# Third evacuation buffer for the first 32 fold tiles, and a shifted schedule for landing the folded matrices

A Trainium2 kernel in raw Bass, reviewed for correctness before it was run.

## The reference

~~~python
import numpy as np
import jax
import jax.numpy as jnp
def _softmax(x, axis=-1):
    return jax.nn.softmax(x, axis=axis)
def _gelu(x):
    return jax.nn.gelu(x, approximate=True)
def _silu(x):
    return jax.nn.silu(x)
def _sigmoid(x):
    return jax.nn.sigmoid(x)
def _layernorm(x, axis=-1, eps=1e-05):
    m = jnp.mean(x, axis=axis, keepdims=True)
    v = jnp.var(x, axis=axis, keepdims=True)
    return (x - m) / jnp.sqrt(v + eps)
def _scatter_add(tgt, idx, src, axis=0):
    return tgt.at[idx].add(src)
def _segment_sum(src, seg, n):
    return jax.ops.segment_sum(src, seg, n)
kernel_name = 'mk_xattn_ffn_d1_seqx_r2_da9967'
def setup_inputs(seed: int=0):
    np.random.seed(seed)
    _w = jnp.asarray
    def _rec_inputs():
        import jax
        import jax.numpy as jnp
        _rk = jax.random.key(seed)
        x = 0.0002279 + 0.9999 * jax.random.normal(jax.random.fold_in(_rk, 1), (16, 1024, 512), jnp.float32)
        _lenS = 1024 - jax.random.randint(jax.random.fold_in(_rk, 7), (16,), 0, max(1, 1024 // 4) + 1, jnp.int32)
        _lenS2 = 64 - jax.random.randint(jax.random.fold_in(_rk, 8), (16,), 0, max(1, 64 // 4) + 1, jnp.int32)
        _ctx_1024P = jax.random.normal(jax.random.fold_in(_rk, 11), (16, 16, 512), jnp.float32)
        _ctx_1024c = jax.random.dirichlet(jax.random.fold_in(_rk, 511), 0.3 * jnp.ones((16,), jnp.float32), (16, 64))
        _ctx_1024t = jnp.einsum('bsk,bkd->bsd', _ctx_1024c, _ctx_1024P)
        _ctx_1024t = _ctx_1024t * jax.lax.rsqrt(jnp.mean(jnp.square(_ctx_1024t)) + 1e-12) * 0.953939
        ctx_1024 = -0.000392918 + 0.999932 * (_ctx_1024t + 0.3 * jax.random.normal(jax.random.fold_in(_rk, 611), (16, 64, 512), jnp.float32))
        fside_Bx16_0 = 0.119436 + 0.907674 * jax.random.normal(jax.random.fold_in(_rk, 12), (16, 16), jnp.float32)
        return (x, ctx_1024, fside_Bx16_0)
    x, ctx_1024, fside_Bx16_0 = _rec_inputs()
    def _L0_xattn_setup():
        import jax, jax.numpy as jnp
        import numpy as np
        DIM = 512
        HEADS = 16
        DIM_HEAD = 64
        INNER = HEADS * DIM_HEAD
        EPS = 1e-05
        def layernorm(x, w, b):
            mu = jnp.mean(x, axis=-1, keepdims=True)
            var = jnp.mean(jnp.square(x - mu), axis=-1, keepdims=True)
            return (x - mu) * jax.lax.rsqrt(var + EPS) * w + b
        key = jax.random.key(seed)
        ks = jax.random.split(key, 9)
        b, n1, n2 = (4, 2048, 128)
        x = jax.random.normal(ks[0], (b, n1, DIM), dtype=jnp.float32)
        latents = jax.random.normal(ks[1], (b, n2, DIM), dtype=jnp.float32)
        shift = jax.random.normal(ks[2], (b, HEADS), dtype=jnp.float32)
        scale = jax.random.normal(ks[3], (b, HEADS), dtype=jnp.float32)
        s = 1.0 / np.sqrt(DIM)
        Wq = jax.random.normal(ks[4], (DIM, INNER), dtype=jnp.float32) * s
        Wkv = jax.random.normal(ks[5], (DIM, 2 * INNER), dtype=jnp.float32) * s
        Wout = jax.random.normal(ks[6], (INNER, DIM), dtype=jnp.float32) * (1.0 / np.sqrt(INNER))
        ln1_w = jnp.ones((DIM,), jnp.float32)
        ln1_b = jnp.zeros((DIM,), jnp.float32)
        ln2_w = jnp.ones((DIM,), jnp.float32)
        ln2_b = jnp.zeros((DIM,), jnp.float32)
        return {'x': x, 'latents': latents, 'shift': shift, 'scale': scale, 'ln1_w': ln1_w, 'ln1_b': ln1_b, 'ln2_w': ln2_w, 'ln2_b': ln2_b, 'Wq': Wq, 'Wkv': Wkv, 'Wout': Wout}
    _L0_xattn_all = _L0_xattn_setup()
    _L0_xattn_in = {k: v for k, v in _L0_xattn_all.items() if k in ('ln1_w', 'ln1_b', 'ln2_w', 'ln2_b', 'Wq', 'Wkv', 'Wout')}
    del _L0_xattn_all
    def _L0_ffn_setup():
        import jax, jax.numpy as jnp
        import numpy as np
        D_MODEL = 512
        key = jax.random.key(seed)
        k_x, k_w, k_a1, k_a2 = jax.random.split(key, 4)
        x = jax.random.normal(k_x, (4, 1024, D_MODEL), dtype=jnp.float32)
        weight = jax.random.normal(k_w, (D_MODEL, D_MODEL), dtype=jnp.float32) * 0.02
        aux_weight1 = jax.random.normal(k_a1, (D_MODEL, D_MODEL), dtype=jnp.float32) * 0.02
        aux_weight2 = jax.random.normal(k_a2, (D_MODEL, D_MODEL), dtype=jnp.float32) * 0.02
        bias = jnp.zeros((D_MODEL,), dtype=jnp.float32)
        return {'x': x, 'weight': weight, 'aux_weight1': aux_weight1, 'aux_weight2': aux_weight2, 'bias': bias}
    _L0_ffn_all = _L0_ffn_setup()
    _L0_ffn_in = {k: v for k, v in _L0_ffn_all.items() if k in ('weight', 'aux_weight1', 'aux_weight2', 'bias')}
    del _L0_ffn_all
    return {'x': x, 'ctx_1024': ctx_1024, 'fside_Bx16_0': fside_Bx16_0, 'L0_xattn_ln1_w': _L0_xattn_in['ln1_w'], 'L0_xattn_ln1_b': _L0_xattn_in['ln1_b'], 'L0_xattn_ln2_w': _L0_xattn_in['ln2_w'], 'L0_xattn_ln2_b': _L0_xattn_in['ln2_b'], 'L0_xattn_Wq': _L0_xattn_in['Wq'], 'L0_xattn_Wkv': _L0_xattn_in['Wkv'], 'L0_xattn_Wout': _L0_xattn_in['Wout'], 'L0_ffn_weight': _L0_ffn_in['weight'], 'L0_ffn_aux_weight1': _L0_ffn_in['aux_weight1'], 'L0_ffn_aux_weight2': _L0_ffn_in['aux_weight2'], 'L0_ffn_bias': _L0_ffn_in['bias']}
def reference(x, ctx_1024, fside_Bx16_0, L0_xattn_ln1_w, L0_xattn_ln1_b, L0_xattn_ln2_w, L0_xattn_ln2_b, L0_xattn_Wq, L0_xattn_Wkv, L0_xattn_Wout, L0_ffn_weight, L0_ffn_aux_weight1, L0_ffn_aux_weight2, L0_ffn_bias):
    import jax
    import jax.numpy as jnp
    def _L0_xattn_ref(x, latents, shift, scale, ln1_w, ln1_b, ln2_w, ln2_b, Wq, Wkv, Wout):
        import jax, jax.numpy as jnp
        import numpy as np
        DIM = 512
        HEADS = 16
        DIM_HEAD = 64
        INNER = HEADS * DIM_HEAD
        EPS = 1e-05
        def layernorm(x, w, b):
            mu = jnp.mean(x, axis=-1, keepdims=True)
            var = jnp.mean(jnp.square(x - mu), axis=-1, keepdims=True)
            return (x - mu) * jax.lax.rsqrt(var + EPS) * w + b
        b = x.shape[0]
        xn = layernorm(x, ln1_w, ln1_b)
        ln = layernorm(latents, ln2_w, ln2_b)
        q = ln @ Wq
        kv = xn @ Wkv
        k, v = jnp.split(kv, 2, axis=-1)
        q = q.reshape(b, -1, HEADS, DIM_HEAD)
        k = k.reshape(b, -1, HEADS, DIM_HEAD)
        v = v.reshape(b, -1, HEADS, DIM_HEAD)
        q = q * (1.0 + scale[:, None, :, None]) + shift[:, None, :, None]
        attn_scale = DIM_HEAD ** (-0.5)
        qk = jnp.einsum('bihd,bjhd->bhij', q.astype(jnp.float32), k.astype(jnp.float32)) * attn_scale
        attn = jax.nn.softmax(qk, axis=-1).astype(v.dtype)
        out = jnp.einsum('bhij,bjhd->bihd', attn, v)
        out = out.reshape(b, -1, INNER)
        return out @ Wout
    def _L0_ffn_ref(x, weight, aux_weight1, aux_weight2, bias):
        import jax, jax.numpy as jnp
        import numpy as np
        D_MODEL = 512
        h = jnp.einsum('btc,cd->btd', x, weight)
        h = jnp.einsum('btc,cd->btd', h, aux_weight1)
        h = jnp.einsum('btc,cd->btd', h, aux_weight2)
        return jnp.tanh(h + bias)
    x = x + _L0_xattn_ref(ctx_1024, _layernorm(x, axis=-1), fside_Bx16_0, fside_Bx16_0, L0_xattn_ln1_w, L0_xattn_ln1_b, L0_xattn_ln2_w, L0_xattn_ln2_b, L0_xattn_Wq, L0_xattn_Wkv, L0_xattn_Wout)
    x = x + _L0_ffn_ref(_layernorm(x, axis=-1), L0_ffn_weight, L0_ffn_aux_weight1, L0_ffn_aux_weight2, L0_ffn_bias)
    return x
_drawn_inputs = setup_inputs
def setup_inputs(seed=0):
    import zlib
    import numpy as np
    out = dict(_drawn_inputs(seed))
    spreads = {'L0_xattn_ln1_w': (1.0, 0.2),
     'L0_xattn_ln1_b': (0.0, 0.1),
     'L0_xattn_ln2_w': (1.0, 0.2),
     'L0_xattn_ln2_b': (0.0, 0.1),
     'L0_ffn_bias': (0.0, 0.1)}
    factors = {}
    for name, (base, spread) in spreads.items():
        noise = np.random.default_rng([zlib.crc32(name.encode()), seed]).standard_normal(out[name].shape)
        drawn = base * np.exp(spread * noise) if base else spread * noise
        out[name] = jnp.asarray(drawn.astype(out[name].dtype))
    for name, factor in factors.items():
        out[name] = (out[name] * factor).astype(out[name].dtype)
    return out
~~~

## The kernel before

This version passed the check below.

Parts that the change does not touch are left out, as marked.

~~~python
from contextlib import ExitStack
import numpy as np
import concourse.bass as bass
from concourse import mybir
F32 = mybir.dt.float32
F32R = mybir.dt.float32r
ALU = mybir.AluOpType
ACT = mybir.ActivationFunctionType
AX_XY = mybir.AxisListType.XY
P = 128
BANK = 512
EPS = 1e-5
B, ROWS, D = 16, 1024, 512
CTX, H, DH = 64, 16, 64
INNER = H * DH
PAIRS = H // 2
DC = D // P
TPB = ROWS // P
T = B * TPB
RING = 8
SCALE = DH ** -0.5
assert DH == CTX == P // 2 and D == BANK and INNER == 2 * BANK and TPB == 8 == RING
def build(nc, x, x_turned, ctx_rows, fs_cols, ln1_w, ln1_b, ln2_w, ln2_b, wqT, wkv, wout, ffn_wT, aux1T, aux2,
          ffn_bias, ident_in, out):
    p_scratch = nc.dram_tensor("p_scratch", (2, P, INNER), F32, kind="Internal").ap()
    bias_scratch = nc.dram_tensor("bias_scratch", (B, INNER), F32, kind="Internal").ap()
    x2_scratch = nc.dram_tensor("x2_scratch", (2, P, D), F32, kind="Internal").ap()
    m_scratch = nc.dram_tensor("m_scratch", (B, DC, 2, P, BANK), F32, kind="Internal").ap()
    wst_scratch = nc.dram_tensor("wst_scratch", (PAIRS * DC, P, 2, P), F32, kind="Internal").ap()
    kv_scratch = nc.dram_tensor("kv_scratch", (2, PAIRS, P, B, CTX), F32, kind="Internal").ap()
# ... lines 31 to 33 left out
    with ExitStack() as ctx:
        def sb(name, cols, dt=F32):
            return ctx.enter_context(nc.sbuf_tensor(name, [P, cols], dt))
        def sem(name):
            return ctx.enter_context(nc.semaphore(name))
# ... lines 39 to 45 left out
        wst = [sb(f"wst{i}", 2 * P, F32R) for i in range(2)]
        evac = sb("evac", BANK)
        xT_hi, xT_lo = sb("xT_hi", D, F32R), sb("xT_lo", D, F32R)
        x2T_hi, x2T_lo = sb("x2T_hi", D, F32R), sb("x2T_lo", D, F32R)
        with nc.sbuf_tensor("stage_more", [P, 4 * D], F32) as stage_more:
            pass
        pT_hi, pT_lo = sb("pT_hi", INNER, F32R), sb("pT_lo", INNER, F32R)
        with nc.sbuf_tensor("bdk", [P, 8 * D], F32R) as bdk:
            pass
        k_raw, k_parts = sb("k_raw", BANK), sb("k_parts", 2 * BANK, F32R)
        k_hi, k_lo = k_parts[:, 0:BANK], k_parts[:, BANK:2 * BANK]
        land = sb("land", BANK)
# ... lines 58 to 68 left out
        def carve():
            at = [0]
            def take(cols):
                at[0] += cols
                assert at[0] <= 16 * D
                return area[:, at[0] - cols:at[0]]
            return take
        take = carve()
        stage = [take(2 * D) for _ in range(3)]
# ... lines 78 to 80 left out
        bq, bn1, mv1, minus_mean = (take(n) for n in (PAIRS, 6, 2, 12))
        ident, fs, F_fac, U_fac = (evac[:, i * P:(i + 1) * P] for i in range(4))
        k0_raw = stage[2]
        ku, bias_out = ctx_in[0:2], (ln2_b_row, ln1_b_row, ln2_w_row)
# ... lines 85 to 88 left out
        S = [take(INNER) for _ in range(2)]
# ... lines 90 to 92 left out
        banks = [ctx.enter_context(nc.psum_tensor(f"bank{i}", [P, BANK], F32)) for i in range(8)]
        S_ps = banks[0:2]
        tile_ps, junk_ps, O_ps, F_ps = banks[4:8]
        first_fold_ps, fold_ps = [banks[i] for i in (2, 3, 7)], banks[0:4]
        kb_ps = banks[0:2]
        m0_ps = [banks[i] for i in (2, 3, 4, 6)]
        def at_least(eng, s, n):
            if not isinstance(n, int) or n > 0:
                eng.wait_ge(s, n)
        def passes(eng, ps, pairs, wait_lo=None, last=True):
            n = 0
            for sh, _, mh, ml in pairs:
# ... lines 105 to 109 left out
            for k, (_, sl, mh, _) in enumerate(pairs):
                mm = eng.matmul(ps, sl, mh, start=False, stop=(k == len(pairs) - 1))
            return mm
        RING_W = 5
        m1_raw = [stage_more[:, i * BANK:(i + 1) * BANK] for i in range(4)] + xr[2:4] + [S[0][:, i * BANK:(i + 1) * BANK] for i in range(2)]
# ... lines 115 to 118 left out
        WQ, WO = pairs_of(wqT), pairs_of(wout)
        chunks = []
        for g in range(2):
            chunks += [(A1[g], M0_hi, M0_lo, g * 1024, None), (A2[g], M1_hi, M1_lo, g * 1024, None)]
        chunks += [(W[g], M0_hi, M0_lo, 2048 + g * 1024, None) for g in range(2)]
        chunks += [(wk_v[1, k], Wo_hi, Wo_lo, k * 1024, None) for k in range(4)]
        WK_FIRST = len(chunks)
        chunks += [(wk_v[0, k], M0_hi, M0_lo, k * 1024, "w3") for k in range(4)]
        WQ_FIRST = len(chunks)
        chunks += [(WQ[g], M1_hi, M1_lo, g * 1024, "w3") for g in range(4)]
        chunks += [(WO[g], Wo_hi, Wo_lo, g * 1024, "k") for g in range(4)]
        CHUNKS = len(chunks)
        turn_bank, prod_ps = banks[0:4], banks[4:8]
        CTX_TILES = B * CTX // P
# ... lines 133 to 158 left out
        CENTERED = {c: n for n, c in enumerate((4, 5, *range(WQ_FIRST, WQ_FIRST + 4)))}
# ... lines 160 to 168 left out
        def evacuated(step, i):
            if step == "turn":
                cut = lambda y: y.rearrange("p (k r) -> p k r", k=DC)
                return [cut(y[:, :])[:, :, i * P:(i + 1) * P] for y in (N_hi, N_lo)] + [cut(turn_bank[i % 4][:])]
            hi, lo, col = (M1_hi, M1_lo, 2048) if step == "a12" else (W3_hi, W3_lo, 0)
            return [y[:, col + i * D:col + (i + 1) * D] for y in (hi, lo)] + [prod_ps[i][:]]
        sems_of = {"a12": s_a12, "w3": s_w3, "turn": s_turn}
        ctx_t = ctx_rows.rearrange("(n p) d -> n p d", p=P)
# ... lines 177 to 332 left out
        def setup_dve(dve):
# ... lines 334 to 338 left out
            for step, i in steps:
                if step == "stats":
# ... lines 341 to 345 left out
                    dve.wait_ge(s_cag, i + 1)
                    dve.tensor_scalar(var1[:], mv1[:, 1:2], EPS, None, ALU.add).then_inc(s_cv, 1)
                if step == "norm":
                    z = ctx_in[i % 3]
# ... lines 350 to 427 left out
        def setup_pe(pe):
            for step, i in pe_steps:
# ... lines 430 to 478 left out
                                                   for k in range(DC)]).then_inc(s_kv, 1)
                if step == "kb":
                    bias_sums(pe, i)
        two = lambda name: [sem(f"{name}{i}") for i in range(2)]
        s_xin = [sem(f"s_xin{i}") for i in range(RING)]
        s_xout = [sem(f"s_xout{i}") for i in range(RING)]
        s_kin, s_vin = sem("s_kin"), sem("s_vin")
        s_xsum1, s_mean1, s_sq1, s_var1, s_rs1 = (sem(n) for n in ("s_xsum1", "s_mean1", "s_sq1", "s_var1", "s_rs1"))
        s_xsum2, s_mean2, s_sq2, s_var2, s_rs2 = (sem(n) for n in ("s_xsum2", "s_mean2", "s_sq2", "s_var2", "s_rs2"))
        s_x2w, s_x2r, s_x2t = sem("s_x2w"), sem("s_x2r"), sem("s_x2t")
        s_xT, s_xT1 = sem("s_xT"), sem("s_xT1")
        s_xTh, s_xTl = sem("s_xTh"), sem("s_xTl")
        s_x2Th, s_x2Tl = sem("s_x2Th"), sem("s_x2Tl")
        s_sc, s_sb, s_mx, s_sub, s_ex = two("s_sc"), two("s_sb"), two("s_mx"), two("s_sub"), two("s_ex")
        s_sum, s_inv, s_p = two("s_sum"), two("s_inv"), two("s_p")
        s_pw, s_pr = two("s_pw"), sem("s_pr")
        s_pt, s_pTh, s_pTl = two("s_pt"), two("s_pTh"), two("s_pTl")
        s_o, s_x2, s_f, s_fb, s_th, s_y = (sem(n) for n in ("s_o", "s_x2", "s_f", "s_fb", "s_th", "s_y"))
        s_m, s_mh, s_ml = (sem(n) for n in ("s_m", "s_mh", "s_ml"))
        s_m1r = two("s_m1r")
        s_m1w = sem("s_m1w")
        s_k0in, s_k0h, s_k0l, s_wstw = (sem(n) for n in ("s_k0in", "s_k0h", "s_k0l", "s_wstw"))
        s_wst, s_tw_half = [sem(f"s_wst{i}") for i in range(4)], two("s_tw_half")
        s_mt, s_tsum, s_tev, s_tw = sem("s_mt"), sem("s_tsum"), sem("s_tev"), sem("s_tw")
        s_land, s_lh, s_ll = sem("s_land"), sem("s_lh"), sem("s_ll")
        s_n, s_nh, s_nl = sem("s_n"), sem("s_nh"), sem("s_nl")
        s_bin = sem("s_bin")
        s_x2a, s_x2n = sem("s_x2a"), sem("s_x2n")
        s_fl, s_fbl, s_thl, s_last = (sem(n) for n in ("s_fl", "s_fbl", "s_thl", "s_last"))
        s_yl, s_bnl, s_rsl = two("s_yl"), sem("s_bnl"), sem("s_rsl")
        s_kh, s_kl = sem("s_kh"), sem("s_kl")
        s_vh, s_vp = sem("s_vh"), sem("s_vp")
        J2 = CTX // 2
        heads = lambda a: a.rearrange("p (h s k j) -> p h k s j", h=2, s=2, j=J2)
        half_of = lambda a, q: a[:, q * BANK:(q + 1) * BANK]
        H2 = H // 2
        def diag(bd, part, half):
            blocks = bd[half * DH:(half + 1) * DH, :].rearrange("p (q c) -> p q c", c=2 * P)
            return blocks[:, :, part * P + half * CTX:part * P + (half + 1) * CTX]
        def bd_cols(bd, p, part, n=1):
            return bd[:, (2 * p + part) * P:(2 * p + part + n) * P]
        def dense(y, half):
            return y[half * DH:(half + 1) * DH, :].rearrange("p (q j) -> p q j", j=CTX)
        def load_x(sp, u, r):
            at_least(sp, s_xout[r], 16 * (u // RING))
# ... lines 524 to 532 left out
        def xT_in(u):
            return S[1][:, 0:D] if u == 1 else xT
        def load_bias(sp, b):
            at_least(sp, s_sb[1], 8 * b)
# ... lines 537 to 542 left out
        def v_raw(b):
            return land[:] if b else hid
        def load_v(sp, b):
            at_least(sp, s_ll, min(8 * b + 1, T - TPB) if b else 0)
# ... lines 547 to 553 left out
        def k0_diag(part, half):
            blocks = bdk[half * DH:(half + 1) * DH, part * 2048:(part + 1) * 2048].rearrange("p (n c) -> p n c", c=P)
            return blocks[:, :, half * CTX:(half + 1) * CTX]
        def k0_dense(half):
            return k0_raw[half * DH:(half + 1) * DH, :].rearrange("p (n j) -> p n j", j=CTX)
        def v_prepare_act(act, b):
            act.wait_ge(s_vin, 16 * b + 16)
# ... lines 561 to 568 left out
        def m_ps(c, b):
            return m0_ps[c % 4][:].rearrange("p (i b a j) -> p i b a j", i=2, b=2, j=J2)[:, :, b]
        def m1_part(c):
            return m1_raw[c // 2][:, (c % 2) * 2 * P:(c % 2 + 1) * 2 * P]
        def m_part(y, c, dt=F32R):
            dc, g = m_where(c)
            cols = half_of(y[:, dc * INNER:(dc + 1) * INNER].bitcast(dt), g // 2)
            return cols.rearrange("p (a k j) -> p k a j", a=4, j=J2)[:, 2 * (g % 2):2 * (g % 2) + 2]
        def m_bank_read(pe, c):
            pe.wait_ge(s_ml, c + 1)
# ... lines 579 to 630 left out
        GROUPS = ((2, 2), (4, 4), (8, 4), (12, 4))
        tile_at = {}
        for m in range(TPB):
            for i, place in enumerate("ABCD"):
                tile_at[2 + m, place] = 4 * m + i
        for m in range(2 * TPB):
            tile_at[TPB + 2 + m, "C"], tile_at[TPB + 2 + m, "D"] = 32 + 2 * m, 32 + 2 * m + 1
        for m in range(8 * TPB):
            tile_at[3 * TPB + 2 + m, "C"] = 64 + m
        TILES = 4 * 32
        assert sorted(tile_at.values()) == list(range(TILES))
        def first_of_pair(t):
            return [tile_at[t, place] // 4 for place in "AC" if tile_at.get((t, place), 1) % 4 == 0]
        wst_bufs = [wst[0][:], wst[1][:], k_hi[:, 2 * P:4 * P], k_lo[:, 2 * P:4 * P]]
        def wst_at(n):
            return (n % 4, n // 4) if n < 32 else (n % 2, 8 + (n - 32) // 2)
        def load_wst(sp, n):
            if n < TILES:
                at_least(sp, s_mt, n - 3 if n < 34 else n - 1)
                i, _ = wst_at(n)
                sp.dma_start(wst_bufs[i].bitcast(F32).rearrange("p (h d) -> p h d", h=2), wst_scratch[n % 32]).then_inc(s_wst[i], 16)
        def load_k(sp, kp):
            if kp < TILES // 4:
                b0, nb = GROUPS[kp // 8]
                at_least(sp, s_kl, kp)
                for half in range(2):
                    sp.dma_start(k_raw[half * DH:(half + 1) * DH, 0:2 * nb * CTX].rearrange("e (h c) -> e h c", h=2),
                                 kv_scratch[0, kp % 8, :, b0:b0 + nb, :].rearrange("(h e) b j -> e h (b j)", h=2)).then_inc(s_kin, 16)
        def k_split_hi(act, kp):
            cols = slice(0, 2 * GROUPS[kp // 8][1] * CTX)
            act.wait_ge(s_kin, 32 * kp + 32)
            at_least(act, s_mt, 4 * kp)
            act.copy(k_hi[:, cols], k_raw[:, cols]).then_inc(s_kh, 1)
        def k_split_lo(eng, kp):
            cols = slice(0, 2 * GROUPS[kp // 8][1] * CTX)
            eng.wait_ge(s_kh, kp + 1)
            eng.tensor_tensor(k_lo[:, cols], k_raw[:, cols], k_hi[:, cols].bitcast(F32), ALU.subtract).then_inc(s_kl, 1)
        def tile_bufs(n):
            nb = GROUPS[n // 32][1]
            at = (n % 2) * 2 * P if nb == 2 else 0
            return nb, tile_ps[:], evac[:, at:at + nb * P]
        def tile_pe(pe, n):
            nb, ps, _ = tile_bufs(n)
            i, before = wst_at(n)
            pe.wait_ge(s_wst[i], 16 * before + 16)
            pe.wait_ge(s_kl, n // 4 + 1)
            if n <= 32:
                at_least(pe, s_tsum, n)
            else:
                pe.wait_ge(s_tev, n)
            for h in range(2):
                own = slice(h * nb * CTX, (h + 1) * nb * CTX)
                st = wst_bufs[i][:, h * P:(h + 1) * P]
                if nb == 2:
                    both = k_parts[:].rearrange("p (s c) -> p s c", s=2)[:, :, own]
                    mm = pe.matmul(half_of_tile(h), st, both, start=True, stop=True)
                else:
                    pe.matmul(ps[:, own], st, k_hi[:, own], start=True, stop=False)
                    mm = pe.matmul(ps[:, own], st, k_lo[:, own], start=False, stop=True)
            mm.then_inc(s_mt, 1)
        def half_of_tile(h):
            return tile_ps[:, h * 2 * P:(h + 1) * 2 * P].rearrange("p (s c) -> p s c", s=2)
        def tile_sum(dve, n):
            _, ps, buf = tile_bufs(n)
            dve.wait_ge(s_tev, n + 1)
            whole = buf.rearrange("p (b h j) -> p h b j", b=2, h=2)
            dve.tensor_tensor(whole, part_of_tile(0), whole, ALU.add).then_inc(s_tsum, 1)
        def part_of_tile(s):
            return tile_ps[:].rearrange("p (h s b j) -> p s h b j", h=2, s=2, b=2)[:, s]
        def tile_evacuate(act, n):
            nb, ps, buf = tile_bufs(n)
            act.wait_ge(s_mt, n + 1)
            if n == 0:
                act.wait_ge(s_kvo, 4 * PAIRS)
            if nb == 2:
                at_least(act, s_tw_half[n % 2], 16 * (n // 2))
            elif n == 32:
                for q in s_tw_half:
                    act.wait_ge(q, 16 * 16)
            else:
                act.wait_ge(s_tw, 16 * (n - 32))
            act.copy(buf.rearrange("p (b h j) -> p h b j", b=nb, h=2),
                     part_of_tile(1) if nb == 2 else ps.rearrange("p (h b j) -> p h b j", h=2, b=nb)).then_inc(s_tev, 1)
        def tile_store(sp, n):
            nb, _, buf = tile_bufs(n)
            b0, p, dc = GROUPS[n // 32][0], n % 32 // 4, n % 4
            if nb == 2:
                sp.wait_ge(s_tsum, n + 1)
            else:
                sp.wait_ge(s_tev, n + 1)
            sp.dma_start(m_scratch[b0:b0 + nb, dc, p // 4, :, (p % 4) * P:(p % 4 + 1) * P].rearrange("b d c -> d b c"),
                         buf.rearrange("p (b c) -> p b c", b=nb)).then_inc(s_tw_half[n % 2] if nb == 2 else s_tw, 16)
        def landed_in(t):
            if t < TPB:
                return t - 1 if t else None
            return t if t < T - TPB else None
        def load_land(sp, l):
            b, j = l // 8, l % 8
            at_least(sp, s_ll, l)
            if b and j == 1:
                sp.wait_ge(s_vp, b + 1)
            if j == 0:
                if b == 0:
                    sp.wait_ge(s_m1w, 16 * 8)
            if j % 4 == 0:
                stored = 16 * (j // 4 + 1)
                if b + 1 == 2:
                    for q in s_tw_half:
                        sp.wait_ge(q, 16 * stored // 2)
                if b + 1 in (4, 8, 12):
                    sp.wait_ge(s_tw, 16 * (32 * ((b + 1) // 4 - 1) + stored))
            sp.dma_start(land[:], m_scratch[b + 1, j % 4, j // 4]).then_inc(s_land, 16)
        def m_land(y, l):
            b, j = l // 8, l % 8
            return half_of(y[(b + 1) % 2][:, (j % 4) * INNER:(j % 4 + 1) * INNER], j // 4).rearrange("p (a k j) -> p a k j", a=4, k=4)
        land_raw = land[:].rearrange("p (k a j) -> p a k j", a=4, k=4)
        def land_hi(act, l):
            b = l // 8
            act.wait_ge(s_land, 16 * l + 16)
            at_least(act, s_sc[1], 8 * b)
            if l == 0:
                act.wait_ge(s_m, 16)
                act.wait_ge(s_wstw, 16 * 16)
            act.copy(m_land(M_hi, l), land_raw).then_inc(s_lh, 1)
        def land_lo(eng, l):
            eng.wait_ge(s_lh, l + 1)
            eng.tensor_tensor(m_land(M_lo, l), land_raw, m_land(M_hi, l).bitcast(F32), ALU.subtract).then_inc(s_ll, 1)
        def fold_banks(b8):
            return fold_ps if b8 else first_fold_ps
        def fold_n_pe(pe, b8, ps, free):
            pe.wait_ge(s_vp, b8 // 8 + 1)
# ... lines 762 to 811 left out
        LAST = T - 1
        ident2, x2_apart, hid_last = evac[:, 0:P], p_moved[:, 0:D], xT
        F_last = (F_ps, O_ps)
        bn_last, mv_last = row_inv[0][:, 0:6], row_inv[0][:, 6:8]
        last_half = lambda a, h: a[:, h * (D // 2):(h + 1) * (D // 2)]
        def x2T_of(u):
            return (xT_hi, xT_lo) if u == LAST - 1 else (x2T_hi, x2T_lo)
        def F_of(u):
            return S_ps[0] if u == LAST - 1 else F_ps
        def tile_of(u):
            return 0 <= u < T
        def scores_pe(pe, t, q):
            M_hi_now, M_lo_now = M_hi[t // TPB % 2], M_lo[t // TPB % 2]
# ... lines 825 to 828 left out
            passes(pe, S_ps[q][:], [(st(xT_hi, k), st(xT_lo, k), mo(M_hi_now, k), mo(M_lo_now, k)) for k in range(DC)],
                   (lambda: pe.wait_ge(s_xTl, t + 1)) if q == 0 else None).then_inc(s_sc[q], 1)
        def slot_sp(sp, t, m):
            def store(place, u=t):
                if (u, place) in tile_at:
                    tile_store(sp, tile_at[u, place])
            def next_wst(place, u=t):
                if (u, place) in tile_at:
                    n = tile_at[u, place]
                    if n < 30:
                        load_wst(sp, n + 4)
                    elif n >= 32:
                        load_wst(sp, n + 2)
            def write_p(q):
                sp.wait_ge(s_p[q], t + 1)
                sp.dma_start(p_scratch[t % 2].rearrange("p (a q c) -> q p a c", a=4, q=2)[q],
                             half_of(S[t % 2], q).rearrange("p (a c) -> p a c", a=4)).then_inc(s_pw[q], 16)
            if 1 < t < T - 1:
                load_xT(sp, t + 1)
            next_wst("D", t - 1)
            if t + 2 < T:
                load_x(sp, t + 2, (t + 2) % RING)
            if t == 0:
                load_xT(sp, 2)
            if tile_of(t - 1):
                u = t - 1
                for q in range(2):
                    sp.wait_ge(s_pw[q], 16 * u + 16)
                at_least(sp, s_pt[1], u)
                for a in range(4):
                    src = p_scratch[u % 2].rearrange("(g r) (a w) -> a r g w", g=4, a=4)[a]
                    sp.dma_start(p_moved[a * J2:(a + 1) * J2, :].rearrange("p (g w) -> p g w", g=4), src).then_inc(s_pr, 16)
            if t == TPB:
                load_land(sp, t)
            store("D", t - 1)
            if t == T - TPB:
                sp.wait_ge(s_tw, 16 * (TILES - 32))
                sp.dma_start(ident2, ident_in).then_inc(s_ident, 16)
            if tile_of(t - 3) and t - 3 < LAST:
                u = t - 3
                sp.wait_ge(s_x2w, 16 * u + 16)
                at_least(sp, s_x2t, u)
                for a in range(4):
                    src = x2_scratch[u % 2].rearrange("(g r) (a c) -> a r g c", g=4, a=4)[a]
                    dst = x2_moved[a * J2:(a + 1) * J2, :].rearrange("p (g c) -> p g c", g=4)
                    sp.dma_start(dst, src).then_inc(s_x2r, 16)
            if t - 5 == LAST:
                r = LAST % RING
                for h in range(2):
                    sp.wait_ge(s_yl[h], 1)
                    sp.dma_start(last_half(out_t[LAST], h), last_half(xr[r], h)).then_inc(s_last, 16)
            elif tile_of(t - 5):
                u, r = t - 5, (t - 5) % RING
                sp.wait_ge(s_y, u + 1)
                sp.dma_start(out_t[bass.ds(u, 1), :, :].rearrange("o p d -> (o p) d"), xr[r]).then_inc(s_xout[r], 16)
            store("A")
            next_wst("A")
            for kp in first_of_pair(t):
                load_k(sp, kp + 1)
            if m == 0 and 0 < t < T:
                load_v(sp, t // TPB)
            elif 1 < t < TPB:
                load_land(sp, t)
            elif TPB <= t < T - TPB - 1:
                load_land(sp, t + 1)
            if m == TPB - 1 and t + 1 < T:
                load_bias(sp, (t + 1) // TPB)
            if t < T:
                write_p(0)
            next_wst("B")
            store("B")
            if t < T:
                write_p(1)
            if tile_of(t - 2) and t - 2 < LAST:
                u = t - 2
                sp.wait_ge(s_x2, u + 1)
                sp.dma_start(x2_scratch[u % 2], xr[u % RING]).then_inc(s_x2w, 16)
            next_wst("C")
            store("C")
            if t < 2:
                load_land(sp, t)
            elif m == 0 and t + 1 < T - TPB:
                load_land(sp, t + 1)
        def slot_pe(pe, t, m):
            st = lambda y, k: y[:, k * P:(k + 1) * P]
            def tile(place):
                if (t, place) in tile_at:
                    tile_pe(pe, tile_at[t, place])
            if t < T:
                for q in range(2):
                    if t == 0:
                        pe.wait_ge(s_ml, 8 * q + 8)
                        pe.wait_ge(s_kbo, 15 + q)
                    elif m == 0:
                        pe.wait_ge(s_ll, t - 4 + 4 * q)
                    elif m == 2 and t > 2:
                        pe.wait_ge(s_nl, t + 3 + q)
                    scores_pe(pe, t, q)
            if t != 2:
                tile("A")
            if t == 0:
                for w in s_m1r:
                    pe.wait_ge(w, 8)
                fold_n_pe(pe, 0, range(3), lambda p: pe.wait_ge(s_kvo, 4 * PAIRS))
            if t == 1:
                fold_n_pe(pe, 0, range(3, 6), None)
            if t == 2:
                fold_n_pe(pe, 0, range(6, 8), None)
                tile("A")
            if tile_of(t - 2):
                u = t - 2
                at_least(pe, s_x2, u)
            for q in range(2):
                if tile_of(t - 2):
# ... lines 943 to 946 left out
                    for k in ks:
                        for mv in (N_hi, N_lo):
                            pe.matmul(O_ps[:], st(pT_hi, k), n_cols(mv, k), start=(k == 0 and mv is N_hi), stop=False)
                    pe.wait_ge(s_pTl[q], u + 1)
                    for k in ks:
# ... lines 952 to 962 left out
            if tile_of(t - 4):
# ... lines 964 to 966 left out
                if u == LAST - 1:
                    pe.wait_ge(s_sb[0], T)
                elif u == LAST:
                    pe.wait_ge(s_fb, u - 1)
                else:
# ... lines 972 to 977 left out
            if m == 1 and 1 < t < T:
                fold_n_pe(pe, t - 1, range(8), lambda p: pe.wait_ge(s_sb[p], t + 1) if p < 2 else None)
            tile("D")
        def slot_act(act, t, m):
# ... lines 982 to 995 left out
            else:
                for kp in first_of_pair(t):
                    k_split_hi(act, kp)
            if tile_of(t - 2):
                pT_hi_part(1, t - 2)
# ... lines 1001 to 1010 left out
            def ln2_stats(u):
                act.wait_ge(s_x2, u + 1)
                layernorm_stats(act, xr[u % RING], st2, var2, eps2, s_xsum2, s_mean2, s_sq2, s_var2, s_rs2, u, u + 1, 1.0)
            if t - 3 == LAST:
                act.wait_ge(s_x2, T)
                act.copy(x2_apart.rearrange("p (k a j) -> p a k j", k=4, a=4),
                         xr[LAST % RING].rearrange("p (a k j) -> p a k j", a=4, k=4)).then_inc(s_x2a, 1)
            if t - 4 == LAST - 1:
                x2T_hi_part(LAST - 1)
                x2T_hi_part(LAST)
                ln2_stats(LAST - 1)
            if t - 5 == LAST:
                for h in range(2):
                    act.wait_ge(s_fbl, h + 1)
                    act.activation(last_half(hid_last, h), last_half(hid_last, h), ACT.Tanh).then_inc(s_thl, 1)
            elif tile_of(t - 5):
                act.wait_ge(s_fb, t - 4)
                act.activation(hid, hid, ACT.Tanh).then_inc(s_th, 1)
            evacuate("D", t - 1)
            if tile_of(t - 4) and t - 4 < LAST - 1:
                ln2_stats(t - 4)
                x2T_hi_part(t - 4)
            if t > 1 and t != TPB and landed_in(t) is not None:
                land_hi(act, landed_in(t))
            if t == 0:
                v_prepare_act(act, 0)
            if t < 2:
                ln1_stats(act, t + 1, t + 1)
            if t < 2:
                xT_split_hi(act, t + 1)
            if t > 2:
                evacuate("A")
            if t < T:
                exp(0)
            if t < 2:
                fold_n_act(act, 0, (range(3), range(3, 5))[t])
            elif t > 2:
                if t == TPB:
                    land_hi(act, TPB)
                if t + 1 < T:
                    ln1_stats(act, t + 1, (t + 1) % RING)
            evacuate("B")
            if t < T:
                exp(1)
            if t == 0:
                k_split_hi(act, 0)
            elif t == 1:
                fold_n_act(act, 0, range(5, 6))
                land_hi(act, 0)
                fold_n_act(act, 0, range(6, 7))
            elif t < T - 1:
                xT_split_hi(act, t + 1)
            if t == 2:
                ln1_stats(act, 3, 3)
            evacuate("C")
            if tile_of(t - 1):
                pT_hi_part(0, t - 1)
            if m == 0 and 0 < t < T:
                v_prepare_act(act, t // TPB)
            if m == 1 and 1 < t < T:
                fold_n_act(act, t - 1, range(8))
            if t == TPB - 1:
                land_hi(act, t)
        def slot_dve(dve, t, m):
            def read_scores(q, t=t):
                dve.wait_ge(s_sc[q], t + 1)
                if m == 0 and q == 0:
                    dve.wait_ge(s_bin, 2 * t + 16)
                if t == 0 and q == 0:
                    dve.wait_ge(s_m1w, 16 * 8)
                dve.wait_ge(s_rs1, t + 1)
                dve.scalar_tensor_tensor(out=half_of(S[t % 2], q), in0=S_ps[q][:], scalar=rs1[:, 0:1],
                                         in1=half_of(bias, q), op0=ALU.mult, op1=ALU.add).then_inc(s_sb[q], 1)
            def maximum(q, t=t):
                dve.wait_ge(s_sb[q], t + 1)
                dve.tensor_reduce(row_max[t % 2][:, q * H2:(q + 1) * H2], heads(half_of(S[t % 2], q)), AX_XY,
                                  ALU.max).then_inc(s_mx[q], 1)
            def inverse_sums(q):
                hs = slice(q * H2, (q + 1) * H2)
                dve.wait_ge(s_ex[q], t + 1)
                dve.tensor_reduce(row_sum[t % 2][:, hs], heads(half_of(S[t % 2], q)), AX_XY, ALU.add).then_inc(s_sum[q], 1)
                dve.wait_ge(s_sum[q], t + 1)
                sums = row_sum[t % 2][:, hs].rearrange("p (h k) -> p h k", h=2).unsqueeze(2).to_broadcast([P, 2, 2, 4])
                dve.reciprocal(row_inv[t % 2][:, q * H:(q + 1) * H].rearrange("p (h s k) -> p h s k", h=2, s=2),
# ... lines 1095 to 1128 left out
            if t - 5 == LAST:
# ... lines 1130 to 1134 left out
                for h in range(2):
                    y = last_half(xr[LAST % RING], h)
                    dve.wait_ge(s_thl, h + 1)
                    dve.tensor_tensor(y, y, last_half(hid_last, h), ALU.add).then_inc(s_yl[h], 1)
            elif tile_of(t - 5):
                u = t - 5
                dve.wait_ge(s_f, u + 1)
# ... lines 1142 to 1145 left out
            if t - 4 == LAST - 1:
# ... lines 1147 to 1151 left out
                dve.wait_ge(s_bnl, 2)
                dve.tensor_scalar(var1[:], mv_last[:, 1:2], EPS, None, ALU.add).then_inc(s_bnl, 1)
            if tile_of(t - 2):
                pT_lo_part(1, t - 2)
# ... lines 1156 to 1160 left out
            if t == 2:
                fold_n_dve(dve, 0, range(6, 8))
            elif t < T:
                read_scores(0)
                maximum(0)
# ... lines 1166 to 1186 left out
            if tile_of(t - 1):
                if t >= 4:
                    dve.wait_ge(s_x2Tl, t - 3)
                elif t >= 2:
                    dve.wait_ge(s_pTl[1], t - 1)
                if t == 1:
# ... lines 1193 to 1204 left out
        def slot_pool(pool, t, m):
# ... lines 1206 to 1216 left out
                pool.tensor_tensor(s, s, inv, ALU.mult).then_inc(s_p[q], 1)
            def pow2(u):
                pool.wait_ge(s_var2, u + 1)
                at_least(pool, s_fb, u)
                pool.tensor_tensor(rs2[:], var2[:], minus_half[:], ALU.pow).then_inc(s_rs2, 1)
            if t != 2:
                for kp in first_of_pair(t):
                    k_split_lo(pool, kp)
            if t - 4 == LAST - 1:
                pow2(LAST - 1)
                pool.wait_ge(s_bnl, 3)
                pool.tensor_tensor(rs1[:], var1[:], minus_half[:], ALU.pow).then_inc(s_rsl, 1)
            if tile_of(t - 5) and t - 5 < LAST:
                u = t - 5
                pool.wait_ge(s_th, u + 1)
                pool.tensor_tensor(xr[u % RING], xr[u % RING], hid, ALU.add).then_inc(s_y, 1)
            if t == 0:
                xT_split_lo(pool, 1)
            if t < T:
                subtract_maximum(0)
            if t == 1:
                xT_split_lo(pool, 2)
            if landed_in(t) is not None and t > 2 and t != TPB:
                land_lo(pool, landed_in(t))
            if t == 1:
                k_split_lo(pool, 0)
            if t < T:
                subtract_maximum(1)
            if t == 0:
                pow1(pool, 1)
            if t == 1:
                pow1(pool, 2)
            if t == 2:
                land_lo(pool, 1)
                xT_split_lo(pool, 3)
            if t == TPB:
                land_lo(pool, TPB)
            if t < T:
                normalise(0)
                normalise(1)
            if t == 1:
                land_lo(pool, 0)
            if 2 < t < T - 1:
                xT_split_lo(pool, t + 1)
            if 1 < t < T - 1:
                pow1(pool, t + 1)
            if tile_of(t - 4) and t - 4 < LAST - 1:
                pow2(t - 4)
            if t == TPB - 1:
                land_lo(pool, t)
        def run(eng, slot):
            for t in range(T + 5):
                slot(eng, t, t % TPB)
        with nc.Block() as block:
            @block.sync
            def _(sp):
                setup_sp(sp)
                run(sp, slot_sp)
                for r in range(RING):
                    sp.wait_ge(s_xout[r], 16 * (T // RING - (r == LAST % RING)))
                sp.wait_ge(s_last, 32)
            @block.tensor
            def _(pe):
                setup_pe(pe)
                pe.wait_ge(s_slo, CHUNKS)
                fold_m_pe(pe)
                run(pe, slot_pe)
            @block.scalar
            def _(act):
                setup_act(act)
                m0_act(act)
# ... lines 1288 to 1297 left out
def kernel(x, ctx_1024, fside_Bx16_0, L0_xattn_ln1_w, L0_xattn_ln1_b, L0_xattn_ln2_w, L0_xattn_ln2_b,
# ... lines 1299 to 1321 left out
    args = [nc.dram_tensor(f"{name}_dram", a.shape, mybir.dt.from_np(a.dtype), kind="ExternalInput").ap()
            for name, a in arrays.items()]
    out = nc.dram_tensor("y_dram", (B, ROWS, D), F32, kind="ExternalOutput").ap()
    build(nc, *args, out)
    r = run_bass_kernel_spmd(nc, [{f"{name}_dram": a for name, a in arrays.items()}], core_ids=[0])
    return r.results[0]["y_dram"]
~~~

## The change

The first 32 tiles, two batches wide, rotate through two halves of `evac`, so each evacuation waits for the store two tiles earlier. During that group half of `k_raw` is idle, so the change uses it as a third half-buffer for tiles 0 to 23, with its own store semaphore, and returns it before the wider K loads begin. It also moves the catch-up of the landing sequence from slots 7 and 8 to slot 5. From slot 6 on, landing `t` is split in slot `t`, and the special cases at slot `TPB` disappear.

~~~diff
--- before.py
+++ after.py
@@ -497,9 +497,9 @@
         s_m, s_mh, s_ml = (sem(n) for n in ("s_m", "s_mh", "s_ml"))
         s_m1r = two("s_m1r")
         s_m1w = sem("s_m1w")
         s_k0in, s_k0h, s_k0l, s_wstw = (sem(n) for n in ("s_k0in", "s_k0h", "s_k0l", "s_wstw"))
-        s_wst, s_tw_half = [sem(f"s_wst{i}") for i in range(4)], two("s_tw_half")
+        s_wst, s_tw_half = [sem(f"s_wst{i}") for i in range(4)], [sem(f"s_tw_half{i}") for i in range(3)]
         s_mt, s_tsum, s_tev, s_tw = sem("s_mt"), sem("s_tsum"), sem("s_tev"), sem("s_tw")
         s_land, s_lh, s_ll = sem("s_land"), sem("s_lh"), sem("s_ll")
         s_n, s_nh, s_nl = sem("s_n"), sem("s_nh"), sem("s_nl")
         s_bin = sem("s_bin")
@@ -652,8 +652,10 @@
         def load_k(sp, kp):
             if kp < TILES // 4:
                 b0, nb = GROUPS[kp // 8]
                 at_least(sp, s_kl, kp)
+                if kp == 8:
+                    sp.wait_ge(s_tw_half[2], 16 * halves_before(32, 2))
                 for half in range(2):
                     sp.dma_start(k_raw[half * DH:(half + 1) * DH, 0:2 * nb * CTX].rearrange("e (h c) -> e h c", h=2),
                                  kv_scratch[0, kp % 8, :, b0:b0 + nb, :].rearrange("(h e) b j -> e h (b j)", h=2)).then_inc(s_kin, 16)
         def k_split_hi(act, kp):
@@ -664,12 +666,16 @@
         def k_split_lo(eng, kp):
             cols = slice(0, 2 * GROUPS[kp // 8][1] * CTX)
             eng.wait_ge(s_kh, kp + 1)
             eng.tensor_tensor(k_lo[:, cols], k_raw[:, cols], k_hi[:, cols].bitcast(F32), ALU.subtract).then_inc(s_kl, 1)
+        half_bufs = [evac[:, 0:2 * P], evac[:, 2 * P:4 * P], k_raw[:, 2 * P:4 * P]]
+        def half_at(n):
+            return n % 3 if n < 24 else n % 2
+        def halves_before(n, i):
+            return sum(half_at(u) == i for u in range(n))
         def tile_bufs(n):
             nb = GROUPS[n // 32][1]
-            at = (n % 2) * 2 * P if nb == 2 else 0
-            return nb, tile_ps[:], evac[:, at:at + nb * P]
+            return nb, tile_ps[:], half_bufs[half_at(n)] if nb == 2 else evac[:]
         def tile_pe(pe, n):
             nb, ps, _ = tile_bufs(n)
             i, before = wst_at(n)
             pe.wait_ge(s_wst[i], 16 * before + 16)
@@ -702,12 +708,12 @@
             act.wait_ge(s_mt, n + 1)
             if n == 0:
                 act.wait_ge(s_kvo, 4 * PAIRS)
             if nb == 2:
-                at_least(act, s_tw_half[n % 2], 16 * (n // 2))
+                at_least(act, s_tw_half[half_at(n)], 16 * halves_before(n, half_at(n)))
             elif n == 32:
-                for q in s_tw_half:
-                    act.wait_ge(q, 16 * 16)
+                for i in range(2):
+                    act.wait_ge(s_tw_half[i], 16 * halves_before(32, i))
             else:
                 act.wait_ge(s_tw, 16 * (n - 32))
             act.copy(buf.rearrange("p (b h j) -> p h b j", b=nb, h=2),
                      part_of_tile(1) if nb == 2 else ps.rearrange("p (h b j) -> p h b j", h=2, b=nb)).then_inc(s_tev, 1)
@@ -718,11 +724,11 @@
                 sp.wait_ge(s_tsum, n + 1)
             else:
                 sp.wait_ge(s_tev, n + 1)
             sp.dma_start(m_scratch[b0:b0 + nb, dc, p // 4, :, (p % 4) * P:(p % 4 + 1) * P].rearrange("b d c -> d b c"),
-                         buf.rearrange("p (b c) -> p b c", b=nb)).then_inc(s_tw_half[n % 2] if nb == 2 else s_tw, 16)
+                         buf.rearrange("p (b c) -> p b c", b=nb)).then_inc(s_tw_half[half_at(n)] if nb == 2 else s_tw, 16)
         def landed_in(t):
-            if t < TPB:
+            if t < 6:
                 return t - 1 if t else None
             return t if t < T - TPB else None
         def load_land(sp, l):
             b, j = l // 8, l % 8
@@ -734,10 +740,10 @@
                     sp.wait_ge(s_m1w, 16 * 8)
             if j % 4 == 0:
                 stored = 16 * (j // 4 + 1)
                 if b + 1 == 2:
-                    for q in s_tw_half:
-                        sp.wait_ge(q, 16 * stored // 2)
+                    for i in range(3):
+                        sp.wait_ge(s_tw_half[i], 16 * halves_before(stored, i))
                 if b + 1 in (4, 8, 12):
                     sp.wait_ge(s_tw, 16 * (32 * ((b + 1) // 4 - 1) + stored))
             sp.dma_start(land[:], m_scratch[b + 1, j % 4, j // 4]).then_inc(s_land, 16)
         def m_land(y, l):
@@ -857,10 +863,8 @@
                 at_least(sp, s_pt[1], u)
                 for a in range(4):
                     src = p_scratch[u % 2].rearrange("(g r) (a w) -> a r g w", g=4, a=4)[a]
                     sp.dma_start(p_moved[a * J2:(a + 1) * J2, :].rearrange("p (g w) -> p g w", g=4), src).then_inc(s_pr, 16)
-            if t == TPB:
-                load_land(sp, t)
             store("D", t - 1)
             if t == T - TPB:
                 sp.wait_ge(s_tw, 16 * (TILES - 32))
                 sp.dma_start(ident2, ident_in).then_inc(s_ident, 16)
@@ -886,11 +890,11 @@
             for kp in first_of_pair(t):
                 load_k(sp, kp + 1)
             if m == 0 and 0 < t < T:
                 load_v(sp, t // TPB)
-            elif 1 < t < TPB:
+            elif 1 < t < 6:
                 load_land(sp, t)
-            elif TPB <= t < T - TPB - 1:
+            elif 5 < t < T - TPB - 1:
                 load_land(sp, t + 1)
             if m == TPB - 1 and t + 1 < T:
                 load_bias(sp, (t + 1) // TPB)
             if t < T:
@@ -906,8 +910,10 @@
             next_wst("C")
             store("C")
             if t < 2:
                 load_land(sp, t)
+            elif t == 5:
+                load_land(sp, 6)
             elif m == 0 and t + 1 < T - TPB:
                 load_land(sp, t + 1)
         def slot_pe(pe, t, m):
             st = lambda y, k: y[:, k * P:(k + 1) * P]
@@ -1029,9 +1035,9 @@
             evacuate("D", t - 1)
             if tile_of(t - 4) and t - 4 < LAST - 1:
                 ln2_stats(t - 4)
                 x2T_hi_part(t - 4)
-            if t > 1 and t != TPB and landed_in(t) is not None:
+            if t > 1 and landed_in(t) is not None:
                 land_hi(act, landed_in(t))
             if t == 0:
                 v_prepare_act(act, 0)
             if t < 2:
@@ -1044,10 +1050,8 @@
                 exp(0)
             if t < 2:
                 fold_n_act(act, 0, (range(3), range(3, 5))[t])
             elif t > 2:
-                if t == TPB:
-                    land_hi(act, TPB)
                 if t + 1 < T:
                     ln1_stats(act, t + 1, (t + 1) % RING)
             evacuate("B")
             if t < T:
@@ -1068,9 +1072,9 @@
             if m == 0 and 0 < t < T:
                 v_prepare_act(act, t // TPB)
             if m == 1 and 1 < t < T:
                 fold_n_act(act, t - 1, range(8))
-            if t == TPB - 1:
+            if t == 5:
                 land_hi(act, t)
         def slot_dve(dve, t, m):
             def read_scores(q, t=t):
                 dve.wait_ge(s_sc[q], t + 1)
@@ -1235,9 +1239,9 @@
             if t < T:
                 subtract_maximum(0)
             if t == 1:
                 xT_split_lo(pool, 2)
-            if landed_in(t) is not None and t > 2 and t != TPB:
+            if t > 2 and landed_in(t) is not None:
                 land_lo(pool, landed_in(t))
             if t == 1:
                 k_split_lo(pool, 0)
             if t < T:
@@ -1248,10 +1252,8 @@
                 pow1(pool, 2)
             if t == 2:
                 land_lo(pool, 1)
                 xT_split_lo(pool, 3)
-            if t == TPB:
-                land_lo(pool, TPB)
             if t < T:
                 normalise(0)
                 normalise(1)
             if t == 1:
@@ -1261,9 +1263,9 @@
             if 1 < t < T - 1:
                 pow1(pool, t + 1)
             if tile_of(t - 4) and t - 4 < LAST - 1:
                 pow2(t - 4)
-            if t == TPB - 1:
+            if t == 5:
                 land_lo(pool, t)
         def run(eng, slot):
             for t in range(T + 5):
                 slot(eng, t, t % TPB)
~~~

## The check

The check is the build for the chip, then a run in the instruction-level simulator with its race detector on. The run must end, and the outputs must be finite and agree with the reference within bounds. The ways it can end:

A. it passes
B. a data race: two accesses to the same memory (SBUF, PSUM or DRAM) that nothing orders, a PSUM bank conflict among them
C. a semaphore race: a wait that different increments can meet, or an increment or clear that is not ordered with a wait and can change what the wait sees
D. deadlock or hang: instructions wait on each other for ever, whether the build finds the cycle, the simulator stops, or the run times out
E. NaN or inf turns up in an output or on the way
F. wrong values: finite, but they differ from the reference by more than the check allows
G. a read of memory that was never written or still holds another tile's data, or an access out of bounds
H. the build refuses the kernel: no space, an operand or instruction that the hardware rules do not allow, or a check of the builder such as low-precision accumulation
I. the chip stops the program with an error

## The review, before the run

**Third half-buffer, space.** `half_bufs[2]` is `k_raw[:, 2 * P:4 * P]`, columns 256 to 511.
- In group 0 `nb` is 2, so `load_k`, `k_split_hi` and `k_split_lo` touch only columns 0 to 255. The two uses are disjoint.
- `bdk` is opened and closed just before `k_raw`, so it probably shares these bytes. The first write here is the evacuation of tile 2, after `act.wait_ge(s_mt, n + 1)`. PE issues that tile after all of `fold_m_pe`.
- ACT has also passed `act.wait_ge(s_m, 16)` in `land_hi(0)` and the `s_kvo` wait at tile 0.

**Handing it back.** `load_k(8)` writes columns 0 to 511. It waits for `16 * halves_before(32, 2)`. Tiles 2, 5, …, 23 make 8, so the value is 128.
- Tile 23 is (7, "D") and is stored at the start of slot 8. `load_k(8)` is issued in slot 9, so the wait can be met and covers the last reader.

**Counts.** Halves 0 and 1 each get 8 tiles below 24 and 4 after, 12 in all. The wait at `n == 32` is therefore 192 on each.
- Tile 24 waits for 8 earlier stores on half 0 (last is 21). Tile 25 waits for 8 on half 1 (last is 22). Tile 26 waits for 9 (last is 24).
- Every evacuation waits for the previous store on its own semaphore, so only one store per semaphore is in flight and no threshold is ambiguous.
- `tile_store` and `tile_evacuate` use the same `half_at`.

**DRAM ordering.** `load_land(8)` waits for tiles 0 to 15. The waits are 6, 5 and 5 stores (96, 80, 80).
- Tile 15 is stored at the start of slot 6, and the load is now in slot 7.
- `load_land(12)` in slot 11 waits for 12, 12 and 8 stores. Tile 31 is stored in slot 10.

**Landing sequence.**
- SP issues 0 and 1 at the ends of slots 0 and 1, then 2 to 5 in the middle of slots 2 to 5. It issues 6 at the end of slot 5, 7 in slot 6, 8 in slot 7, and 9 at the end of slot 8. Each index appears once.
- ACT and Pool take 4 and then 5 in slot 5, then 6, 7 and 8 in slots 6, 7 and 8, in the same order.

**Deadlock, the doubtful place.** `store("A")` waits for `s_tsum`, hence for `evacuate("A")`, which ACT runs, from slot 3 on, after `land_hi(landed_in(t))`. Landing `t` must therefore be issued before `store("A")` of slot `t`, from slot 6 on, where `landed_in(t)` is `t`. For 6, 7 and 8 it is, in the slot before.
- The least trusted line is `load_land(sp, 6)` at the end of slot 5. It blocks SP until Pool's `land_lo(5)`, the last act of its slot 5.
- That needs ACT's `land_hi(5)`, which needs landing 5 from the middle of slot 5. It also needs tile 14's evacuation, whose half-2 wait is 64, met by tile 11's store at the start of slot 5.
- Pool's earlier work needs `s_p`, `xT` for row 6 (loaded at the start of slot 5) and `s_fb >= 1`. None of it needs SP's slot 6.

**Land buffer and M.** `load_land` still waits for `s_ll >= l`.
- `load_v(1)` waits for `s_ll >= 9`, met by `land_lo(8)` in slot 8. `load_land(9)` still waits for `s_vp`.
- `land_hi(8)` overwrites `M_hi[0]` only after `s_sc[1] >= 8`, so all scores of batch 0 are done. `land_lo(8)` follows through `s_lh`.
- PE at slot 8 waits for `s_ll` of 4 and 8, both reachable.

**Rest.** Shapes are unchanged at 256 columns of F32. ACT writes the whole half before DVE or DMA reads it. PSUM handover (`s_mt`, `s_tev`, `s_tsum`) and the arithmetic are untouched. One more semaphore is added: about 111 are visible, with the setup ones on top, against the 256 on the core, of which some are reserved. What remains is a use of `k_raw` in lines not shown.

A 87%, B 4%, C 1%, D 5%, E 0.5%, F 1%, G 0.5%, H 1%, I 0%.

Forecast: A

## The result

The version passed the check. It also gave the right result on a Trainium2 chip.

## Which parts matter

Each of these was run through the same check:

- the change without its part at lines 501 to 656 (from `s_wst, s_tw_half = [sem(f"s_wst{i}") for i in range(4)], two("s_tw_hal`) of the kernel before: was refused by the build ("IndexError: list index out of range /   line 1269, in run: slot(eng, t, t % TPB) /   line 909, in slot_sp: store("C")")
- the change without its part at lines 738 to 862 (from `for q in s_tw_half:`) of the kernel before: deadlocked ("DeadlockException: Deadlock detected! / simulate(): machine quiescent with 12 timeline(s) still parked — deadlock: /   core 0 I-16658: parked on SemWait { wait: SyncWait { sync_type: semaphore, id: 235, ant_name: Some("s_land"), wait_mode: sem_ge_imm, wait_value: Some(144), wait_reg: None }, receive_overhead_ns: 4 }")

## Why

**The third half-buffer.** `half_bufs[2]` is `k_raw[:, 2 * P:4 * P]`, columns 256 to 511. While `nb` is 2, `load_k` and both splits touch only columns 0 to 255, so K data and evacuated tiles never overlap. Within the half, `tile_evacuate` waits for `16 * halves_before(n, half_at(n))`, which means every earlier store from that half. One store per semaphore is therefore in flight, and each multiple of 16 has one meaning.

**Handing it back.** Tiles 2, 5, …, 23 use the half, eight in all. `load_k(8)` writes columns 0 to 511 and first waits for `16 * halves_before(32, 2)`, which is 128. Tile 23 is `(7, "D")`, and SP stores it at the start of slot 8. Tile 28 is `(9, "A")`, so SP issues `load_k(8)` in slot 9. In the shown code this wait orders the store's read before the load's write. The Trainium skill's page "DMA: Bandwidth & Descriptors" says that two DMAs on one queue are not ordered and that the full semaphore count is. Leaving out only this wait is not run.

**Three semaphores.** With `two("s_tw_half")` kept, the build stopped with "IndexError: list index out of range" in `store("C")`. Tile 2 is `(2, "C")` and is the first to index entry 2, which fits. That run also dropped the `load_k` wait, but it ended at build time, so it says nothing about the wait.

**Thresholds for reading M back.** `load_land(8)` waits for tiles 0 to 15. The new waits are 6, 5 and 5 stores, or 96, 80 and 80. Tile 15 is stored at the start of slot 6, and the load is issued in slot 7.

The run without the part at lines 738 to 862 kept `16 * stored // 2`, which is 128 on each of the three semaphores.
- In code order SP's slot 7 has `store("A")` (tile 20), then `load_land(8)`, then `store("B")` (tile 21). At the load, half 0 has had tiles 0, 3, …, 18, seven stores, or 112.
- The eighth is tile 21, which SP would issue after the load. SP thus waits for its own later instruction.
- ACT runs on to `land_hi(8)` in slot 8 and waits for `16 * 8 + 16`, which is 144. That is the value in the deadlock message.

The message line shown names `s_land`; SP's stop is worked out from the code. The omitted part runs to line 862, so that run also kept the old `if t == TPB:` load, which would issue landing 8 a second time in slot 8. SP never gets that far.

**Landing order.** From slot 3 on, ACT runs `land_hi(landed_in(t))` before `evacuate("A")`, and SP's `store("A")` waits for that tile. In slots 6 to 9, where `landed_in(t)` is `t`, landing `t` must therefore be issued before `store("A")` of slot `t`. Landing 6 is issued at the end of slot 5, 7 in slot 6 and 8 in slot 7. Putting landing 6 after `store("A")` in slot 6 would make ACT wait for SP and SP for ACT (not run).

At the end of slot 5, `load_land(6)` waits for `s_ll >= 6`, given by Pool's `land_lo(5)` at the end of its slot 5. That rests on landing 5, issued earlier in SP's slot 5, and on the earlier slot-5 work of ACT and Pool that the review traced; in the code shown none of it needs SP's slot 6.

**Reuse of M and `land`.** `land_hi(8)` overwrites `M_hi[0]` only after `s_sc[1] >= 8`, the last scores of batch 0. `load_land` still waits for `s_ll >= l`.

**Not settled.** No run tests the `load_k(8)` wait alone, or the moved landings alone. Other uses of `k_raw` may sit in lines left out; the passing race detector is the evidence there. No timing is shown, so the gain is not shown either.

## On a chip

The version also gave the right result on a Trainium2 chip, though how many runs were made is not shown. The design asks little of timing: every wait on these stores is for a full multiple of 16 with one store per semaphore in flight, as the code shows, and the Trainium skill's page "DMA: Bandwidth & Descriptors" makes the full count the proof that data has landed. Whether the chip runs it faster rests on nothing shown.

## The review in hindsight

The forecast was right. Two steps decided it.

The first was counting stores per semaphore: "The waits are 6, 5 and 5 stores (96, 80, 80)", set beside the slot in which tile 15 is stored. The run without lines 738 to 862 shows that this was a live risk. With 128 on each semaphore the machine deadlocks, and the same count of SP's stores up to slot 7 shows why.

The second was the rule "Landing `t` must therefore be issued before `store("A")` of slot `t`", checked for 6, 7 and 8. The review then followed `load_land(sp, 6)` back to instructions that SP had already issued. No run shown isolates this step.

The hand-back of `k_raw` was also counted correctly: 8 stores, 128, tile 23 in slot 8 and the load in slot 9. No flaw that bears on the result shows in the argument; one slip is that Pool's work "needs `s_p`", where the line shown has Pool's own multiply increment `s_p`. Its closing reservation, other uses of `k_raw` in lines not shown, was fair.

## What to carry to other kernels

When a rotation grows from two buffers to three, recompute every threshold on its semaphores from the actual assignment of items to buffers; a kept "half of them each" asked here for stores that the waiting queue had not yet issued, and deadlocked. Count at the waiter's place in its own queue which increments that queue has already issued. If the extra buffer is borrowed from another tensor, make the tensor's next write to that part wait for every DMA that reads the borrowed part.
